# A change to a kernel

A Trainium2 kernel in Tile for eight cores. Each change is traced through the code before it is run; then its result is given, and at the end why.

## The inputs

From the reference program:

~~~python
kernel_name = 'mk_xattn_ffn_d1_seqx_r2_a49de9'
~~~

The reference program's inputs, by name, type and shape, before any split over the cores:

~~~text
x: bfloat16 [2, 2048, 512]
ctx_768: bfloat16 [2, 77, 384]
L0_xattn_Wq: bfloat16 [512, 512]
L0_xattn_Wk: bfloat16 [384, 512]
L0_xattn_Wv: bfloat16 [384, 512]
L0_xattn_Wo: bfloat16 [512, 512]
L0_xattn_bo: bfloat16 [512]
L0_ffn_gate_w: bfloat16 [8, 512]
L0_ffn_w1: bfloat16 [8, 512, 2048]
L0_ffn_w2: bfloat16 [8, 2048, 512]
~~~

## The kernel

This version passes the check below.

~~~python
import numpy as np
import ml_dtypes
import concourse.bass as bass
from concourse import mybir
from concourse.libnrt import (
    PhysicalAddress,
    get_dma_mask_from_physical,
    logical_to_physical_core_id,
    physical_to_logical_core_id,
)
DT = mybir.dt
BF = DT.bfloat16
F32 = DT.float32
I32 = DT.int32
I16 = DT.int16
U32 = DT.uint32
ACT = mybir.ActivationFunctionType
OP = mybir.AluOpType
AX = mybir.AxisListType
ALL8 = ("core_a", "core_b", "hbm")
G = [list(range(8))]
NB, T, D, H, DH, NE, F, NK, CK = 2, 2048, 512, 8, 64, 8, 2048, 77, 384
K = 512
EPS = 1e-5
BIG = 4096.0
STEPS = [2.0**18, 2.0**13, 2.0**8, 2.0**3, 1.0]
def input_shard_spec():
    return {
        "x": (None, ALL8, None),
        "L0_ffn_w1": (ALL8, None, None),
        "L0_ffn_w2": (ALL8, None, None),
    }
def _const_bf():
    p = np.arange(128)
    tri = (p[:, None] < p[None, :]).astype(np.float64) - 1.0
    ones = np.ones((128, 128))
    iota = np.tile(p[None, :].astype(np.float64), (128, 1))
    sel = np.zeros((128, H, NK))
    for h in range(H):
        sel[h, h, :] = -1.0
    vals = np.zeros((128, 16, 2))
    vals[:, :, 0] = np.arange(16)[None, :]
    vals[:, :, 1] = p[:, None]
    parts = [tri, ones, iota, vals.reshape(128, -1)]
    offs = np.cumsum([0] + [q.shape[1] for q in parts])
    bf = ml_dtypes.bfloat16
    return np.eye(128).astype(bf), sel[:8].reshape(8, -1).astype(bf), np.concatenate(parts, 1).astype(bf), [int(o) for o in offs]
def _const_f32():
    rows = []
    for r, s in enumerate(STEPS):
        rows.append(np.arange(32) * s)
    for r, s in enumerate(STEPS):
        rows.append(np.full(32, s))
    rows.append((np.arange(32, dtype=np.int32) * (int(STEPS[0]) << 7)).view(np.float32))
    for r, s in enumerate(STEPS):
        rows.append(np.arange(32) * s - 0.5)
    return np.tile(np.concatenate(rows)[None, :], (128, 1)).astype(np.float32)
def drain(g, n=10**6):
    for _ in range(n):
        if next(g, StopIteration) is StopIteration:
            return False
    return True
def kernel(tc, ins, outs):
    nc = tc.nc
    x, ctx, out = ins["x"], ins["ctx_768"], outs[0]
    id_np, sel_np, cb_np, co = _const_bf()
    cf_np = _const_f32()
    id_d = nc.inline_tensor(id_np, name="idbf")
    sel_d = nc.inline_tensor(sel_np, name="selbf")
    cb_d = nc.inline_tensor(cb_np, name="cbf")
    fold_np = (np.arange(240)[None, :] == 112 + (np.arange(128) % 16)[:, None]).astype(ml_dtypes.bfloat16)
    fold_d = nc.inline_tensor(fold_np, name="foldbf")
    cf_d = nc.inline_tensor(cf_np, name="cf32")
    agd = [nc.dram_tensor(f"agd{b}", [T, D], BF) for b in range(NB)]
    cuts = [[(0, 256), (256, 512)], [(0, 256), (256, 384), (384, 512)]]
    dns = [[nc.dram_tensor(f"dns{b}{h}", [T, c1 - c0], BF) for h, (c0, c1) in enumerate(cuts[b])] for b in range(NB)]
    ET = mybir.EngineType
    with (
        tc.sbuf_pool(name="cst", bufs=1) as cst,
        tc.sbuf_pool(name="wk", bufs=2) as wk,
        tc.psum_pool(name="pb", bufs=5) as pb,
        tc.psum_pool(name="pt", bufs=2) as pt,
        tc.psum_pool(name="ps", bufs=1) as ps,
        tc.manual_schedule(engines={ET.PE, ET.DVE, ET.Activation, ET.Pool, ET.SP}),
    ):
        V_, A_, P_, G_ = nc.vector, nc.scalar, nc.tensor, nc.gpsimd
        identt = cst.tile([128, 128], BF, name="identt")
        selt = cst.tile([128, H * NK], BF, name="selt")
        cb = cst.tile([128, cb_np.shape[1]], BF, name="cb")
        cf = cst.tile([128, cf_np.shape[1]], F32, name="cf")
        xt = cst.tile([128, NB, 2, D], BF, name="xt")
        ctx_t = cst.tile([NK, NB, CK], BF, name="ctx_t")
        wts = cst.tile([128, 16, D], BF, name="wts")
        wq, wkk, wv, wo = wts[:, 0:4], wts[:, 4:7], wts[:, 7:10], wts[:, 10:14]
        bo = cst.tile([128, D], BF, name="bo")
        fold = cst.tile([128, 240], BF, name="fold")
        gw = cst.tile([NE, D], BF, name="gw")
        w1 = cst.tile([128, 4, F], BF, name="w1")
        w2 = cst.tile([128, 16, D], BF, name="w2")
        zt = cst.tile([128, 2, D], BF, name="zt")
        warm = cst.tile([128, 512], BF, name="warm")
        pid = nc.sync.partition_id()
        ident = identt[:]
        tri = cb[:, co[0] : co[1]]
        ones = cb[:, co[1] : co[2]]
        iota = cb[:, co[2] : co[3]]
        vals = cb[:, co[3] : co[4]].rearrange("p (c v) -> p c v", v=2)
        sel = selt[:].rearrange("p (h j) -> p h j", h=H)
        iot = [cf[:, r * 32 : (r + 1) * 32] for r in range(5)]
        first = cf[:, 320:352]
        ioth = [cf[:, 352 + r * 32 : 352 + (r + 1) * 32] for r in range(5)]
        mhalf = cst.tile([128, 2], F32, name="mhalf")
        mxz = cst.tile([128, NB, 2, 128], BF, name="mxz")
        row1 = cst.tile([128, 128], BF, name="row1")
        V_.memset(warm[:], 0.0)
        V_.memset(bo[:], 0.0)
        V_.memset(row1[:], 0.0)
        V_.memset(row1[0:1, :], 1.0)
        V_.memset(mxz[:], 0.0)
        G_.memset(selt[:], 0.0)
        G_.memset(mhalf[:], -0.5)
        kbd = cst.tile([128, NB, 4, 2 * NK], BF, name="kbd")
        v1 = cst.tile([NK, NB, H, DH + 1], BF, name="v1")
        ebase = cst.tile([128, 2, NE], F32, name="ebase")
        G_.memset(kbd[:], 0.0)
        G_.memset(v1[:, :, :, DH : DH + 1], 1.0)
        G_.memset(ebase[:], float(np.e))
        nhalf = cst.tile([128, 128], BF, name="nhalf")
        G_.memset(nhalf[:], -0.5)
        for t in range(2):
            nc.scalar.dma_start(out=xt[:, 0, t], in_=x[0, t * 128 : (t + 1) * 128, :])
        nc.scalar.dma_start(out=identt[:], in_=id_d[:, :])
        nc.sync.dma_start(out=wkk, in_=ins["L0_xattn_Wk"][:, :].rearrange("(t p) f -> p t f", p=128))
        nc.sync.dma_start(out=ctx_t[:], in_=ctx[:, :, :].rearrange("b j c -> j b c"))
        nc.sync.dma_start(out=wq, in_=ins["L0_xattn_Wq"][:, :].rearrange("(t p) f -> p t f", p=128))
        nc.scalar.dma_start(out=selt[0:8], in_=sel_d[:, :])
        nc.sync.dma_start(out=bo[0:1], in_=ins["L0_xattn_bo"][:].unsqueeze(0))
        nc.sync.dma_start(out=wv, in_=ins["L0_xattn_Wv"][:, :].rearrange("(t p) f -> p t f", p=128))
        nc.sync.dma_start(out=gw[:], in_=ins["L0_ffn_gate_w"][:, :])
        nc.sync.dma_start(out=xt[:, 1], in_=x[1].rearrange("(t p) d -> p t d", p=128))
        nc.sync.dma_start(out=wo, in_=ins["L0_xattn_Wo"][:, :].rearrange("(t p) f -> p t f", p=128))
        nc.sync.dma_start(out=cb[:], in_=cb_d[:, :])
        nc.sync.dma_start(out=cf[:], in_=cf_d[:, :])
        for q in range(4):
            nc.sync.dma_start(out=w1[:, q], in_=ins["L0_ffn_w1"][0, q * 128 : (q + 1) * 128, :])
        def warmup(n, pool=None, tag="big"):
            pw = (pool or pb).tile([128, 512], F32, name="pw", tag=tag)
            for _ in range(n):
                P_.matmul(pw[:], lhsT=warm[:, 0:128], rhs=warm[:], start=True, stop=True)
        ctxT = cst.tile([128, 3, NB, NK], BF, name="ctxT")
        def ctx_transposes():
            for b in range(NB):
                p_t = pb.tile([128, 3, 128], BF, name="p_t", tag="big")
                for t in range(3):
                    P_.transpose(p_t[:, t, :NK], ctx_t[:, b, t * 128 : (t + 1) * 128], ident[:NK, :NK])
                A_.copy(ctxT[:, :, b], p_t[:, :, :NK])
        def k_proj():
            for g in range(2):
                pk = (ps if g else pb).tile([128, 2, NB, NK], F32, name="pk", tag="s" if g else "big")
                for i in range(2):
                    for t in range(3):
                        P_.matmul(
                            pk[:, i].rearrange("p b j -> p (b j)"),
                            lhsT=wkk[:, t, (2 * g + i) * 128 : (2 * g + i + 1) * 128],
                            rhs=ctxT[:, t].rearrange("p b j -> p (b j)"),
                            start=t == 0,
                            stop=t == 2,
                        )
                views = [
                    (cp, kbd[lo : lo + 64, :, 2 * g : 2 * g + 2, c : c + NK].rearrange("p b i j -> p i b j"), pk[lo : lo + 64])
                    for cp, lo, c in ((vcp, 0, 0), (acp, 64, NK))
                ]
                for cp, dst, src in views[::-1] if g else views:
                    cp(dst, src)
        def v_proj(b, pool, tag, cp):
            pv = pool.tile([NK, H, DH], F32, name="pv", tag=tag)
            for t in range(3):
                P_.matmul(pv[:].rearrange("p h d -> p (h d)"), lhsT=ctxT[:, t, b], rhs=wv[:, t], start=t == 0, stop=t == 2)
                yield "v"
            cp(v1[:, b, :, 0:DH], pv[:])
        gwT = cst.tile([128, 4, 2, NE], BF, name="gwT")
        gc = cst.tile([NE, 2, D], BF, name="gc")
        gm = cst.tile([NE, 2], F32, name="gm")
        def gate_center():
            A_.activation(gc[:, 1], gw[:], ACT.Copy, accum_out=gm[:, 0:1])
            A_.mul(gm[:, 1:2], gm[:, 0:1], -1.0 / D)
            A_.activation(gc[:, 0], gw[:], ACT.Identity, bias=gm[:, 1:2])
        def gate_low():
            V_.scalar_tensor_tensor(gc[:, 1], gw[:], gm[:, 1:2], gc[:, 0], op0=OP.add, op1=OP.subtract)
        def gw_transposes():
            pg = ps.tile([128, 4, 2, NE], BF, name="pg", tag="s")
            for t in range(4):
                for v in range(2):
                    P_.transpose(pg[:, t, v], gc[:, v, t * 128 : (t + 1) * 128], ident[:NE, :NE])
            A_.copy(gwT[:], pg[:])
        x1 = cst.tile([128, NB, 2, D], F32, name="x1")
        def ln_stats(mv, rs, srcs):
            sts = []
            for src in srcs:
                st = wk.tile([128, 6], F32, name="st", bufs=4)
                V_.bn_stats(st[:], src)
                sts.append(st)
            yield "st"
            for i, st in enumerate(sts):
                V_.bn_aggr(mv[:, i], st[:])
            V_.tensor_scalar(rs, mv[:, :, 1], EPS, None, op0=OP.add)
            G_.tensor_tensor(rs, rs, mhalf[:, : len(sts)], op=OP.pow)
        def transpose_to(dst, src, cp):
            p_t = pt.tile([128, 4, 128], BF, name="p_t4", tag="tr")
            for t in range(4):
                P_.transpose(p_t[:, t], src[:, t * 128 : (t + 1) * 128], ident)
            cp(dst, p_t[:])
        vcp, acp = V_.tensor_copy, A_.copy
        probs, xl2 = {}, {}
        def attention(b):
            pys, sims = [], []
            def residual(t):
                py = pb.tile([128, D], F32, name="py", tag="big")
                P_.matmul(py[:], lhsT=ident, rhs=xt[:, b, t], start=True, stop=False)
                pys.append(py)
            def bias(t):
                P_.matmul(pys[t][:], lhsT=row1[:], rhs=bo[:], start=False, stop=False)
            if b == 0:
                for t in range(2):
                    residual(t)
                yield "py"
            mv = wk.tile([128, 2, 2], F32, name="mv")
            rs = wk.tile([128, 2], F32, name="rs")
            yield from ln_stats(mv[:], rs[:], [xt[:, b, 0], xt[:, b, 1]])
            yield "stats"
            xlT = wk.tile([128, 4, 256], BF, name="xlT")
            xls = []
            for t in range(2):
                xl = wk.tile([128, D], BF, name="xl")
                V_.tensor_scalar(xl[:], xt[:, b, t], mv[:, t, 0:1], rs[:, t : t + 1], op0=OP.subtract, op1=OP.mult)
                xls.append(xl)
            yield "xl"
            for t in range(2) if b == 0 else (1, 0):
                transpose_to(xlT[:, :, t * 128 : (t + 1) * 128], xls[t][:], acp if t == 1 else vcp)
                yield f"xlT{t}"
            yield "xlT"
            nm1 = wk.tile([128, 2], F32, name="nm1")
            V_.tensor_scalar(nm1[:], mv[:, :, 0], -1.0, None, op0=OP.mult)
            qT = wk.tile([128, 4, 256], BF, name="qT")
            mT = wk.tile([128, 256], BF, name="mT")
            mx = mxz[:, b]
            def qproj(i):
                pq = pb.tile([128, 256], F32, name="pq", tag="big")
                for t in range(4):
                    P_.matmul(pq[:], lhsT=wq[:, t, i * 128 : (i + 1) * 128], rhs=xlT[:, t], start=t == 0, stop=t == 3)
                acp(qT[:, i], pq[:])
            def sim(i):
                own = b == 0 and i == 3
                pe_ = (ps if own else pb).tile([NK, 2, 256], F32, name="pe_", tag="s" if own else "big")
                for a in range(2):
                    P_.matmul(pe_[:, a], lhsT=kbd[:, b, i, a * NK : (a + 1) * NK], rhs=qT[:, i], start=a == 0, stop=False)
                sims.append(pe_)
            def rowmax(t, hf):
                psm = pt.tile([128, 4, NK], F32, name="psm", tag="tr")
                for i in range(2):
                    P_.matmul(
                        psm[:, 2 * i : 2 * i + 2].rearrange("p a j -> p (a j)"),
                        lhsT=qT[:, 2 * hf + i, t * 128 : (t + 1) * 128],
                        rhs=kbd[:, b, 2 * hf + i],
                        start=True,
                        stop=True,
                    )
                V_.tensor_reduce(mx[:, t, 4 * hf : 4 * hf + 4], psm[:], axis=AX.X, op=OP.max)
            for i in range(4):
                qproj(i)
                if b == 1:
                    yield f"q{i}"
                elif i == 2:
                    rowmax(0, 0)
            if b == 0:
                rowmax(1, 0)
                sim(0)
                rowmax(0, 1)
                sim(1)
                rowmax(1, 1)
                sim(2)
                yield "mx"
            else:
                yield "q"
                for t in range(2):
                    for hf in range(2):
                        rowmax(t, hf)
                        sim(2 * t + hf)
                        yield f"mx{t}{hf}"
            def max_turn():
                p_m = pt.tile([128, 256], BF, name="p_m", tag="tr")
                for t in range(2):
                    P_.transpose(p_m[:, t * 128 : (t + 1) * 128], mx[:, t], ident)
                acp(mT[:], p_m[:])
            max_turn()
            if b == 0:
                yield "turn"
                sim(3)
            yield "mT"
            eT = []
            for i in range(4):
                for a in range(2):
                    P_.matmul(sims[i][:, a], lhsT=sel[:, 2 * i + a], rhs=mT[:], start=False, stop=a == 1)
                e = wk.tile([NK, 2, 256], BF, name="eT", bufs=4)
                A_.activation(e[:], sims[i][:], ACT.Exp, scale=DH**-0.5)
                eT.append(e)
                yield f"e{i}"
            if b == 1:
                residual(0)
                bias(0)
            yield "exp"
            aT = wk.tile([128, 4, 256], BF, name="aT", bufs=1)
            ats = {}
            def av(i):
                po = pb.tile([128, 2, 2, DH + 1], F32, name="pav", tag="big")
                for t in range(2):
                    for a in range(2):
                        P_.matmul(
                            po[:, t, a], lhsT=eT[i][:, a, t * 128 : (t + 1) * 128], rhs=v1[:, b, 2 * i + a], start=True, stop=True
                        )
                rc = wk.tile([128, 2, 2], F32, name="rc", bufs=4)
                at = wk.tile([128, 2, 2, DH], BF, name="at", bufs=4)
                V_.reciprocal(rc[:], po[:, :, :, DH])
                V_.tensor_tensor(at[:], po[:, :, :, 0:DH], rc[:].unsqueeze(3).to_broadcast([128, 2, 2, DH]), op=OP.mult)
                ats[i] = at
            def turn(i):
                p_t = pt.tile([128, 256], BF, name="p_a", tag="tr")
                for t in range(2):
                    P_.transpose(p_t[:, t * 128 : (t + 1) * 128], ats[i][:, t].rearrange("p a d -> p (a d)"), ident)
                acp(aT[:, i], p_t[:])
            def proj(i):
                for t in range(2):
                    P_.matmul(pys[t][:], lhsT=aT[:, i, t * 128 : (t + 1) * 128], rhs=wo[:, i], start=False, stop=i == 3)
            for i in range(2):
                av(i)
                if b == 0 or i == 1:
                    if b == 1:
                        residual(i)
                    bias(i)
                yield f"av{i}"
            av(2)
            yield "av2"
            turn(0)
            av(3)
            yield "av3"
            turn(1)
            proj(0)
            turn(2)
            yield "aT2"
            proj(1)
            yield "pj1"
            turn(3)
            proj(2)
            yield "aT3"
            proj(3)
            yield "wo"
            if b == 1:
                for t in range(2):
                    acp(x1[:, b, t], pys[t][:])
                yield "x1c"
            src = [x1[:, b, t] if b == 1 else pys[t][:] for t in range(2)]
            xl2[b] = wk.tile([128, 2, D], BF, name="xl2")
            xc = wk.tile([128, 2, D], BF, name="xc", bufs=1)
            mv = wk.tile([128, 2, 2], F32, name="mv2")
            nm = wk.tile([128, 2], F32, name="nm")
            rs = wk.tile([128, 2], F32, name="rs2")
            x2T = wk.tile([128, 4, 256], BF, name="x2T", bufs=1)
            sts = {}
            for t in (1, 0):
                A_.activation(xc[:, 1 - t], src[1 - t], ACT.Identity, bias=nm1[:, 1 - t : 2 - t])
                sts[t] = wk.tile([128, 6], F32, name="st", bufs=4)
                V_.bn_stats(sts[t][:], src[t])
                if b == 0:
                    yield f"st2{t}"
            yield "st2"
            def ln2_scalars():
                for t in (1, 0):
                    V_.bn_aggr(mv[:, t], sts[t][:])
                V_.tensor_scalar(rs[:], mv[:, :, 1], EPS, None, op0=OP.add)
                G_.tensor_tensor(rs[:], rs[:], mhalf[:], op=OP.pow)
                V_.tensor_scalar(nm[:], mv[:, :, 0], -1.0, None, op0=OP.mult)
            ln2_scalars()
            for t in range(2):
                transpose_to(x2T[:, :, t * 128 : (t + 1) * 128], xc[:, t], acp if t == 1 and b == 0 else vcp)
                yield f"x2T{t}"
            yield "x2T"
            psc = ps.tile([128, 2, 2, NE], F32, name="psc", tag="s")
            if b == 0:
                for t in range(2):
                    for i in range(8):
                        P_.matmul(
                            psc[:, t, 0], lhsT=x2T[:, i // 2, t * 128 : (t + 1) * 128], rhs=gwT[:, i // 2, i % 2], start=i == 0, stop=i == 7
                        )
                lg = psc[:, :, 0]
            else:
                for t in range(2):
                    for i in range(4):
                        P_.matmul(
                            psc[:, t].rearrange("p v e -> p (v e)"),
                            lhsT=x2T[:, i, t * 128 : (t + 1) * 128],
                            rhs=gwT[:, i].rearrange("p v e -> p (v e)"),
                            start=i == 0,
                            stop=i == 3,
                        )
                lgs = wk.tile([128, 2, NE], F32, name="lgs")
                lg = lgs[:]
            yield "psc"
            if b == 1:
                A_.copy(lg, psc[:, :, 0])
                V_.tensor_tensor(lg, lg, psc[:, :, 1], op=OP.add)
            def normalize():
                V_.tensor_tensor(nm[:, 1:2], nm[:, 1:2], rs[:, 1:2], op=OP.mult)
                V_.tensor_scalar(xl2[b][:, 0], src[0], nm[:, 0:1], rs[:, 0:1], op0=OP.add, op1=OP.mult)
                A_.activation(xl2[b][:, 1], src[1], ACT.Identity, bias=nm[:, 1:2], scale=rs[:, 1:2])
            if b == 1:
                normalize()
            m8 = wk.tile([128, 2], F32, name="m8")
            s8 = wk.tile([128, 2], F32, name="s8")
            e8 = wk.tile([128, 2, NE], F32, name="e8")
            pp = wk.tile([128, NE, 2], F32, name="pp")
            V_.tensor_reduce(m8[:], lg, axis=AX.X, op=OP.max, negate=True)
            if b == 0:
                V_.tensor_tensor(m8[:], m8[:], rs[:], op=OP.mult)
                for t in range(2):
                    A_.activation(
                        e8[:, t], lg[:, t], ACT.Exp, bias=m8[:, t : t + 1], scale=rs[:, t : t + 1], accum_out=s8[:, t : t + 1]
                    )
            else:
                for t in range(2):
                    V_.tensor_scalar(e8[:, t], lg[:, t], m8[:, t : t + 1], rs[:, t : t + 1], op0=OP.add, op1=OP.mult)
                G_.tensor_tensor(e8[:], ebase[:], e8[:], op=OP.pow)
                V_.tensor_reduce(s8[:], e8[:], axis=AX.X, op=OP.add)
            V_.reciprocal(s8[:], s8[:])
            V_.tensor_tensor(
                pp[:].rearrange("p e t -> p t e"), e8[:], s8[:].unsqueeze(2).to_broadcast([128, 2, NE]), op=OP.mult
            )
            probs[b] = pp
            yield "probs"
            if b == 0:
                normalize()
            for t in range(2 if b == 0 else 0):
                yield f"x1{t}"
                acp(x1[:, b, t], pys[t][:])
            yield "x1"
        V = {b: cst.tile([128, 8, 2], F32, name=f"V{b}") for b in range(NB)}
        def exchange_probs(b):
            with tc.collective(replica_groups=G, shared_outs=[V[b][:]], sems=1) as cc:
                inc = cc.remote_dma_broadcast_einops(V[b][:], probs[b][:], remote_sem=cc.sems[0], rearrange="R p S t -> S p R t")
                cc.wait_inc(cc.sems[0], inc, acquire=[V[b][:]])
        def exchange_rows(b):
            agv = agd[b][:, :].rearrange("(r t p) d -> p r t d", p=128, t=2)
            with tc.collective(replica_groups=G, shared_outs=[agv], sems=1) as cc:
                inc = cc.remote_dma_broadcast_einops(agv, xl2[b][:], remote_sem=cc.sems[0], repeat="R p t d -> S p R t d")
                cc.wait_inc(cc.sems[0], inc, acquire=[agv])
        idx, gate = {}, {}
        def topk(b):
            v = V[b][:].rearrange("p r t -> p (r t)")
            split = b == 0
            cd = 11 if split else 8
            ki = wk.tile([128, 16], I32, name="ki")
            kf = wk.tile([128, 16], F32, name="kf")
            ws = wk.tile([128, 6, 32], F32, name="ws")
            V_.tensor_copy(ws[:, 0:5], cf[:, 160:320].rearrange("p (r c) -> p r c", r=5))
            V_.memset(ws[:, 0, 0:1], 0.0)
            vv = wk.tile([128, 16, 4], BF, name="vv")
            V_.tensor_copy(vv[:, :, 0:2], vals)
            yield "prep"
            V_.tensor_scalar(ki[:], v.bitcast(I32), 7, None, op0=OP.logical_shift_right)
            df = {}
            def differences(r, lo, hi, eng=G_):
                nt = 8 if r == 4 else 32
                if lo == 0:
                    df[r] = wk.tile([128, 16, 32], F32, name=f"df{r}", bufs=1)
                eng.tensor_tensor(
                    df[r][:, lo:hi, :nt],
                    kf[:, lo:hi].unsqueeze(2).to_broadcast([128, hi - lo, nt]),
                    (ioth if split and lo else iot)[r][:, :nt].unsqueeze(1).to_broadcast([128, hi - lo, nt]),
                    op=OP.subtract,
                )
            for r in range(5):
                nt = 8 if r == 4 else 32
                cmp = wk.tile([128, 16, 32], BF, name="cmp")
                signs = split and r > 0
                if r == 0:
                    for c0 in (0, 8):
                        V_.tensor_tensor(
                            cmp[:, c0 : c0 + 8],
                            v[:, c0 : c0 + 8].unsqueeze(2).to_broadcast([128, 8, 32]),
                            first.unsqueeze(1).to_broadcast([128, 8, 32]),
                            op=OP.is_ge,
                        )
                        if c0 == 0:
                            V_.tensor_copy(kf[:], ki[:])
                            differences(1, 0, cd)
                            if not split:
                                differences(1, cd, 16)
                                for r2 in range(2, 5):
                                    differences(r2, 0, 16)
                    if split:
                        differences(1, cd, 16, V_)
                else:
                    for lo, hi in ((0, 6), (6, cd)) if split else ((0, cd),):
                        V_.tensor_scalar(cmp[:, lo:hi, :nt], df[r][:, lo:hi, :nt], ws[:, r, 0:1], None, op0=OP.is_ge)
                    if signs:
                        A_.activation(cmp[:, cd:16, :nt], df[r][:, cd:16, :nt], ACT.Sign, bias=ws[:, r, 0:1], scale=-1.0)
                    else:
                        V_.scalar_tensor_tensor(
                            cmp[:, 0:8, :nt], df[r][:, 8:16, :nt], ws[:, r, 0:1], cmp[:, 0:8, :nt], op0=OP.is_ge, op1=OP.add
                        )
                if r == 0 and not split:
                    V_.tensor_tensor(cmp[:, 0:8], cmp[:, 0:8], cmp[:, 8:16], op=OP.add)
                if r == 0:
                    V_.tensor_copy(vv[:, :, 2], v)
                    V_.tensor_tensor(vv[:, :, 3], v, vv[:, :, 2], op=OP.subtract)
                fold = not split and r in (0, 4)
                if fold:
                    V_.tensor_tensor(cmp[:, 0:4, :nt], cmp[:, 0:4, :nt], cmp[:, 4:8, :nt], op=OP.add)
                yield f"cmp{r}"
                if r == 0 and split:
                    for r2 in range(2, 5):
                        differences(r2, 0, cd)
                        differences(r2, cd, 16)
                pc = ps.tile([128, 32], F32, name="pc", tag="s")
                order = [*range(6), *range(cd, 16), *range(6, cd)] if signs else range(16 if split else 4 if fold else 8)
                for n, j in enumerate(order):
                    P_.matmul(pc[:, :nt], lhsT=nhalf[:] if signs and j >= cd else ones, rhs=cmp[:, j, :nt], start=n == 0, stop=n == len(order) - 1)
                jk = wk.tile([128, 32], F32, name="jk")
                V_.scalar_tensor_tensor(
                    jk[:, :nt],
                    pc[:, :nt],
                    float(K - 64 * (16 - cd) if signs else K),
                    ws[:, r, :nt],
                    op0=OP.is_ge,
                    op1=OP.mult,
                    accum_out=ws[:, r + 1, 0:1],
                )
            th = ws[:, 5, 0:1]
            m = wk.tile([128, 2, 16], BF, name="m")
            V_.tensor_scalar(m[:, 0], kf[:], th, None, op0=OP.is_gt)
            V_.tensor_scalar(m[:, 1], kf[:], th, None, op0=OP.is_equal)
            cs = wk.tile([128, 2, 16], BF, name="cs")
            mf = m[:].rearrange("p a c -> p (a c)")
            V_.tensor_tensor_scan(cs[:].rearrange("p a c -> p (a c)"), ones[:, :32], mf, 0.0, op0=OP.mult, op1=OP.add)
            yield "masks"
            pf = ps.tile([128, 2, 16], F32, name="pf", tag="s")
            pff = pf[:].rearrange("p a c -> p (a c)")
            P_.matmul(pff, lhsT=tri, rhs=mf, start=True, stop=False)
            P_.matmul(pff, lhsT=ones, rhs=cs[:].rearrange("p a c -> p (a c)"), start=False, stop=True)
            s2 = wk.tile([128, 2, 16], F32, name="s2")
            si = wk.tile([128, 16], I16, name="si")
            sp = wk.tile([128, 16], I16, name="sp")
            s_t = wk.tile([128, 16], I16, name="s_t")
            V_.scalar_tensor_tensor(s2[:], pf[:], -BIG, m[:], op0=OP.add, op1=OP.mult)
            V_.scalar_tensor_tensor(si[:], s2[:, 0], BIG, s2[:, 1], op0=OP.add, op1=OP.add)
            V_.tensor_scalar(s_t[:], si[:], 7, None, op0=OP.logical_shift_right)
            V_.tensor_scalar(sp[:], si[:], 127, None, op0=OP.bitwise_and)
            oht = wk.tile([128, 16, 4], BF, name="oht")
            V_.tensor_tensor(
                oht[:],
                iotm[:, 0:4, 0].unsqueeze(1).to_broadcast([128, 16, 4]),
                s_t[:].unsqueeze(2).to_broadcast([128, 16, 4]),
                op=OP.is_equal,
            )
            rh = wk.tile([128, 16, 4, 4], BF, name="rh")
            (G_ if split else V_).tensor_tensor(
                rh[:],
                oht[:].unsqueeze(2).to_broadcast([128, 16, 4, 4]),
                vv[:].unsqueeze(3).to_broadcast([128, 16, 4, 4]),
                op=OP.mult,
            )
            ohp = wk.tile([128, 128, 16], BF, name="ohp", bufs=1)
            for lo, hi in ((0, 8), (8, 12), (12, 16)):
                V_.tensor_tensor(
                    ohp[:, :, lo:hi],
                    iotm[:, :, 0 : hi - lo],
                    sp[:, lo:hi].unsqueeze(1).to_broadcast([128, 128, hi - lo]),
                    op=OP.is_equal,
                )
            yield "ohp"
            po = ps.tile([128, 4, 4], F32, name="po", tag="s")
            for c in range(16):
                P_.matmul(
                    po[:].rearrange("p v t -> p (v t)"),
                    lhsT=ohp[:, :, c],
                    rhs=rh[:, c].rearrange("p v t -> p (v t)"),
                    start=c == 0,
                    stop=c == 15,
                )
            idx[b] = wk.tile([128, 4], U32, name="idx")
            gate[b] = wk.tile([128, 4], F32, name="gate")
            for t in range(4):
                V_.tensor_scalar(
                    idx[b][:, t : t + 1], po[:, 0, t : t + 1], 128.0, po[:, 1, t : t + 1], op0=OP.mult, op1=OP.add
                )
                if b == 0:
                    yield f"idx{t}"
            os_ = wk.tile([128, 4], F32, name="os_")
            V_.tensor_copy(os_[:], po[:, 3])
            V_.tensor_tensor(gate[b][:], po[:, 2], os_[:], op=OP.add)
            yield "idx"
        iotm = cst.tile([128, 128, 8], I16, name="iotm")
        def make_iotm():
            G_.tensor_copy(iotm[:], iota.unsqueeze(2).to_broadcast([128, 128, 8]))
        xinT, xi = {}, {}
        def gather(b, ts=(0, 1, 2, 3)):
            if 0 in ts:
                xinT[b] = wk.tile([128, 4, K], BF, name="xinT")
            for t in ts:
                xi[b, t] = wk.tile([128, D], BF, name="xi", bufs=4)
                G_.indirect_dma_start(
                    out=xi[b, t][:],
                    out_offset=None,
                    in_=agd[b][:, :],
                    in_offset=bass.IndirectOffsetOnAxis(ap=idx[b][:, t : t + 1], axis=0),
                )
        def gather_T(b, t):
            transpose_to(xinT[b][:, :, t * 128 : (t + 1) * 128], xi[b, t][:], vcp)
        def ffn1_tile0(b, hT):
            for g4 in range(4):
                ph = pb.tile([128, 4, 128], F32, name="ph0", tag="big")
                for f in range(4):
                    for t in range(4):
                        P_.matmul(
                            ph[:, f],
                            lhsT=w1[:, t, (g4 * 4 + f) * 128 : (g4 * 4 + f + 1) * 128],
                            rhs=xinT[b][:, t, 0:128],
                            start=t == 0,
                            stop=t == 3,
                        )
                A_.activation(hT[:, g4 * 4 : g4 * 4 + 4, 0:128], ph[:], ACT.Gelu)
                yield "f0"
        def ffn1(b, hT, lo):
            n = K - lo
            for f in range(16):
                ph = pb.tile([128, K], F32, name="ph", tag="big")
                for t in range(4):
                    P_.matmul(ph[:, :n], lhsT=w1[:, t, f * 128 : (f + 1) * 128], rhs=xinT[b][:, t, lo:], start=t == 0, stop=t == 3)
                A_.activation(hT[:, f, lo:], ph[:, :n], ACT.Gelu)
                yield "f1"
        HD = D // 2
        scat = {}
        def scatter(b, h, t, src):
            si = G_.indirect_dma_start(
                out=dns[b][h][:, :],
                out_offset=bass.IndirectOffsetOnAxis(ap=idx[b][:, t : t + 1], axis=0),
                in_=src,
                in_offset=None,
            ).ins
            for o in scat.setdefault((b, h), []):
                tc.declare_no_dep(si, o, reason="an expert's selected tokens are distinct rows")
            scat[b, h].append(si)
        def ffn2(b, hT, h):
            c0, c1 = cuts[b][h]
            for t in range(4):
                ys = wk.tile([128, HD], BF, name="ysh", bufs=8)[:, : c1 - c0]
                p2 = pb.tile([128, c1 - c0], F32, name="p2h", tag="big")
                for f in range(16):
                    P_.matmul(p2[:], lhsT=hT[:, f, t * 128 : (t + 1) * 128], rhs=w2[:, f, c0:c1], start=f == 0, stop=f == 15)
                    if f % 4 == 3:
                        yield "f2"
                if b == 1:
                    A_.activation(ys, p2[:], ACT.Copy, scale=gate[b][:, t : t + 1])
                else:
                    V_.tensor_scalar(ys, p2[:], gate[b][:, t : t + 1], None, op0=OP.mult)
                scatter(b, h, t, ys)
        big = cst.tile([128, 8, 2, D], BF, name="a2")
        ald0 = nc.dram_tensor("ald0", [8, 128, 2, 2, D // 2], BF)
        al0 = ald0[:].rearrange("r p h t d -> p r h t d")
        al1 = wts[:].rearrange("p (r t) d -> p r t d", t=2)
        bigf = big[:].rearrange("p r t d -> p (r t d)")
        a2 = [
            [bigf[:, 16 * c0 : 16 * c1].rearrange("p (r t d) -> p r t d", r=8, t=2) for c0, c1 in cuts[b]] for b in range(NB)
        ]
        fin = cst.tile([128, 2 * D], BF, name="finh")
        fin0 = fin[:].rearrange("p (h t d) -> p h t d", h=2, t=2)
        fin1 = fin[:].rearrange("p (t d) -> p t d", t=2)
        def send_dense(cc, sems, b, h, split, done=None):
            dv = dns[b][h][:, :].rearrange("(s t p) d -> s t p d", s=8, t=2)
            if split:
                for sem, (t, q) in zip(sems, split):
                    inc = cc.remote_dma_broadcast_einops(
                        a2[b][h][q, :, t], dv[:, t, q], remote_sem=sem, local_sem=done, rearrange="R S p d -> S p R d"
                    )
                for sem, (t, q) in zip(sems, split):
                    cc.wait_inc(sem, inc, acquire=[a2[b][h][q, :, t]])
            else:
                inc = cc.remote_dma_broadcast_einops(
                    a2[b][h],
                    dns[b][h][:, :],
                    remote_sem=sems[0],
                    local_sem=done,
                    rearrange="R (S t p) d -> S p R t d",
                    sizes={"S": 8, "t": 2, "p": 128},
                )
                cc.wait_inc(sems[0], inc, acquire=[a2[b][h]])
        def send_rank0(cc, parts, done, arrivals=(), finished=(), own=True):
            for arm in tc.SwitchCoreId([ET.Pool], n=128):
                first = arm.logical - arm.logical % 8
                phys = [logical_to_physical_core_id(first + r, arm.node_id_4, trn_type="TRN2") for r in range(8)]
                pa = PhysicalAddress.from_phys(phys[0], node_id=arm.node_id_4)
                legal = [get_dma_mask_from_physical(p, phys[0]) for p in phys]
                fewest = min(bin(m).count("1") for m in legal)
                common = legal[0]
                for m in legal:
                    common &= m
                same = bin(common).count("1") == fewest
                masks = [m & ~common if same and m & ~common else m for m in legal]
                count = [bin(m).count("1") for m in masks]
                r = arm.logical % 8
                if not own:
                    count[0] = 0
                for sem, dst, src in parts if count[r] else ():
                    cc.remote_dma(
                        dst(r),
                        src,
                        remote_sem=sem[r // 4] if isinstance(sem, tuple) else sem,
                        local_sem=done,
                        pid=pa.pnc,
                        routing_id=pa.rid,
                        dma_engine_mask=masks[r],
                    )
                for n, src in finished if count[r] else ():
                    cc.wait_inc(done, n * count[r], acquire_for_writing=[src])
                for sem, n, acq in arrivals if r == 0 else ():
                    cc.wait_inc(sem, n(count) if callable(n) else n * sum(count), acquire=acq if isinstance(acq, list) else [acq])
        def reduce_tree(b, h, ts):
            v = a2[b][h]
            for n in (4, 2, 1):
                V_.tensor_tensor(v[:, 0:n, ts], v[:, 0:n, ts], v[:, n : 2 * n, ts], op=OP.add)
            dst = fin1[:, ts, slice(*cuts[b][h])] if b == 1 else fin0[:, h, ts]
            V_.tensor_tensor(dst, v[:, 0, ts], x1[:, b, ts, slice(*cuts[b][h])], op=OP.add)
        c0, c1 = cuts[1][2]
        stacked = bigf[:, 16 * c0 : 16 * c1].rearrange("p (t g d) -> p t g d", t=2, g=8)
        def send_stacked(cc, sems, split, done):
            dv = dns[1][2][:, :].rearrange("(s t g p) d -> s t g p d", s=8, t=2, g=8)
            for sem, (t, q) in zip(sems, split):
                gs = slice(q.start // 16, q.stop // 16)
                inc = cc.remote_dma_broadcast_einops(
                    stacked[:, t, gs], dv[:, t, gs], remote_sem=sem, local_sem=done, rearrange="R S g p d -> S (R p) g d"
                )
            for sem, (t, q) in zip(sems, split):
                gs = slice(q.start // 16, q.stop // 16)
                cc.wait_inc(sem, inc, acquire=[stacked[:, t, gs]])
        def reduce_pe(t, q):
            pr = pb.tile([128, c1 - c0], F32, name="pr", tag="big")
            gs = range(q.start // 16, q.stop // 16)
            for g in gs:
                P_.matmul(pr[:], lhsT=fold[:, 112 - 16 * g : 240 - 16 * g], rhs=stacked[:, t, g], start=g == gs[0], stop=g == gs[-1])
            V_.tensor_tensor(fin1[q, t, c0:c1], pr[q], x1[q, 1, t, c0:c1], op=OP.add)
        every = slice(0, 128)
        low, high = slice(0, 64), slice(64, 128)
        def write_out(b, h, ts, last=None, rs=slice(0, 8)):
            ov = out[b].rearrange("(r t p) d -> p r t d", r=8, t=2)
            c = slice(cuts[b][h][0], cuts[b][last or h][1])
            with tc.If(pid == 0):
                for t, q in ts:
                    nc.sync.dma_start(out=ov[q, rs, t, c], in_=al1[q, rs, t, c] if b == 1 else al0[:, :, h, t])
        def until(g, name):
            for s in g:
                if s == name:
                    return
        a0, a1 = attention(0), attention(1)
        warmup(7)
        until(a0, "py")
        warmup(2)
        until(a0, "xl")
        ctx_transposes()
        until(a0, "xlT")
        k_proj()
        until(a0, "mx")
        gate_center()
        v0g = v_proj(0, pt, "tr", acp)
        drain(v0g, 2)
        until(a0, "turn")
        drain(v0g)
        until(a0, "mT")
        until(a1, "st")
        gate_low()
        until(a1, "stats")
        until(a0, "av3")
        until(a1, "xl")
        t0 = topk(0)
        until(t0, "prep")
        until(a0, "st21")
        until(a1, "xlT1")
        v1g = v_proj(1, pb, "big", acp)
        drain(v1g, 3)
        until(a0, "st2")
        gw_transposes()
        until(a0, "x2T0")
        until(a0, "x2T")
        warmup(1)
        until(a1, "xlT0")
        drain(v1g)
        until(a1, "xlT")
        until(a0, "psc")
        warmup(1)
        until(a0, "probs")
        make_iotm()
        G_.memset(zt[:], 0.0)
        exchange_probs(0)
        until(a1, "q")
        until(a0, "x10")
        until(t0, "cmp0")
        exchange_rows(0)
        until(t0, "cmp1")
        until(a1, "mx00")
        warmup(1, pt, "tr")
        until(a0, "x11")
        until(t0, "cmp2")
        until(a1, "mx01")
        warmup(1, pt, "tr")
        until(a0, "x1")
        until(t0, "cmp3")
        until(a1, "mx10")
        warmup(1, pt, "tr")
        until(t0, "cmp4")
        until(a1, "mx11")
        warmup(1, pt, "tr")
        until(t0, "masks")
        until(a1, "mT")
        until(t0, "ohp")
        until(a1, "exp")
        until(a1, "av0")
        until(t0, "idx0")
        gather(0, (0,))
        for t in range(1, 4):
            until(a1, f"av{t}")
            until(t0, f"idx{t}")
            gather(0, (t,))
        G_.memset(w2[:, :, 0:1], 0.0)
        nc.sync.dma_start(out=fold[:], in_=fold_d[:, :])
        for q in range(4):
            nc.sync.dma_start(out=w2[:, q * 4 : (q + 1) * 4], in_=ins["L0_ffn_w2"][0, q * 512 : (q + 1) * 512, :].rearrange("(t p) d -> p t d", p=128))
        until(a1, "aT3")
        until(t0, "idx")
        hT0 = wk.tile([128, 16, K], BF, name="hT")
        gather_T(0, 0)
        until(a1, "x1c")
        until(a1, "st2")
        f0 = ffn1_tile0(0, hT0)
        drain(f0, 1)
        gather_T(0, 1)
        drain(f0, 1)
        until(a1, "x2T0")
        gather_T(0, 2)
        drain(f0, 1)
        until(a1, "x2T")
        gather_T(0, 3)
        drain(f0)
        def zero(b):
            V_.memset(zt[:, b, 0:1], 0.0)
            for h, (c0, c1) in enumerate(cuts[b]):
                w = c1 - c0
                nc.sync.dma_start(
                    out=dns[b][h][:, :].rearrange("(p s) d -> p (s d)", p=128).rearrange("p (s d) -> p s d", d=D),
                    in_=zt[:, b].unsqueeze(1).to_broadcast([128, 16 * w // D, D]),
                )
        def other():
            yield 0.7
            until(a1, "x1")
            exchange_probs(1)
            t1 = topk(1)
            until(t1, "cmp0")
            exchange_rows(1)
            zero(0)
            yield 8.6
            waits = {"masks": 0.9, "ohp": 2.7}
            for nm in t1:
                yield waits.get(nm, 1.3)
            gather(1)
            clock["gathered"] = True
            yield 4.6
            for t in range(4):
                gather_T(1, t)
                yield 0.5
            zero(1)
        o = other()
        clock = {"now": 0.0, "due": next(o), "gathered": False}
        def drive(f, unit, n=10**6, until_gathered=False):
            while n and not (until_gathered and clock["gathered"]) and drain(f, 1):
                n -= 1
                clock["now"] += unit
                while clock["now"] >= clock["due"]:
                    clock["due"] = clock["now"] + next(o, 1e9)
        drive(ffn1(0, hT0, 128), 0.79)
        hT1 = wk.tile([128, 16, K], BF, name="hT")
        with tc.collective(replica_groups=G, shared_outs=[big[:], ald0[:]], sems=5) as cc:
            s = cc.sems
            def p2p(h, sem, **kw):
                send_rank0(cc, [(sem, lambda r: al0[:, r, h], fin0[:, h])], s[1], arrivals=[(sem, 1, al0[:, :, h])], **kw)
            drive(ffn2(0, hT0, 0), 0.525)
            f = ffn2(0, hT0, 1)
            drive(f, 0.525, 13)
            send_dense(cc, s[0:1], 0, 0, False)
            drive(f, 0.525)
            drain(o)
            send_dense(cc, s[2:3], 0, 1, False)
            f = ffn1(1, hT1, 0)
            reduce_tree(0, 0, 0)
            reduce_tree(0, 0, 1)
            p2p(0, s[3])
            write_out(0, 0, ((0, every), (1, every)))
            reduce_tree(0, 1, 0)
            reduce_tree(0, 1, 1)
            p2p(1, s[4], finished=[(2, fin[:])])
            write_out(0, 1, ((0, every), (1, every)))
            drain(f)
            drain(ffn2(1, hT1, 0))
        with tc.collective(replica_groups=G, shared_outs=[big[:], wts[:]], sems=18) as cc:
            s = cc.sems
            both = slice(0, 2)
            def part(h, t, sem, q=every):
                c = slice(*cuts[1][h])
                return sem, lambda r: al1[q, r, t, c], fin1[q, t, c]
            def landed(h, t, sem, n=1, q=every):
                return sem, n, al1[q, 1:, t, slice(*cuts[1][h])]
            f = ffn2(1, hT1, 1)
            drain(f, 12)
            send_dense(cc, s[0:2], 1, 0, ((0, every), (1, every)), done=s[2])
            drain(f)
            f = ffn2(1, hT1, 2)
            drain(f, 9)
            reduce_tree(1, 0, 0)
            c0_ = slice(*cuts[1][0])
            near, far = slice(0, 4), slice(4, 8)
            send_rank0(
                cc,
                [part(0, 0, (s[17], s[3]))],
                s[4],
                [(s[17], lambda n: sum(n[1:4]), al1[:, 1:4, 0, c0_])],
                own=False,
            )
            drain(f, 4)
            send_dense(cc, s[5:6], 1, 1, False, done=s[2])
            drain(f)
            reduce_tree(1, 0, 1)
            send_rank0(cc, [part(0, 1, s[3])], s[4], [
                (s[3], lambda n: sum(n[4:]) + sum(n), [al1[:, 4:, 0, c0_], al1[:, 1:, 1, c0_]]),
            ], own=False)
            acp(al1[:, 0, :, 0:256], fin1[:, :, 0:256])
            write_out(1, 0, ((0, every),), rs=near)
            reduce_tree(1, 1, both)
            send_rank0(cc, [part(1, t, s[6]) for t in range(2)], s[4], [landed(1, both, s[6], 2)], own=False)
            acp(al1[:, 0, :, 256:384], fin1[:, :, 256:384])
            pieces = ((0, slice(0, 32)), (0, slice(32, 64)), (0, high), (1, low), (1, high))
            send_stacked(cc, s[7:12], pieces, s[2])
            write_out(1, 0, ((1, every),))
            write_out(1, 0, ((0, every),), rs=far)
            warmup(18)
            for t, q in pieces:
                reduce_pe(t, q)
                acp(al1[q, 0, t, 384:512], fin1[q, t, 384:512])
            last = pieces
            send_rank0(
                cc,
                [part(2, t, s[12 + i], q) for i, (t, q) in enumerate(last)],
                s[4],
                [landed(2, t, s[12 + i], 1, q) for i, (t, q) in enumerate(last)],
                [(9, fin[:])],
                own=False,
            )
            write_out(1, 1, last, 2)
            cc.wait_inc(
                s[2],
                8 * G_.remote_dma_broadcast_local_sem_inc,
                acquire_for_writing=[d[:, :] for d in dns[1]],
                block_collective=True,
            )
~~~

## The check

Each version is built for the chip and then run in the instruction-level simulator with its race detector on. The run must end, and the outputs must be finite and agree with the reference within bounds. A version can fail by a data race, a semaphore race, a deadlock, NaN or inf, wrong values, a read of memory that it has not written, or a refusal by the build. The simulator fills memory that was never written with NaN and refuses most reads of bytes that still belong to an earlier tile. Tile gives a tile its slot at its first write; tiles of one tag take their slots in the order in which the code first writes them, while other ready work may be reordered; a deadlock over slots is found when the kernel is built.

## Change 1, to the kernel above

~~~diff
--- before.py
+++ after.py
@@ -548,7 +548,7 @@
             P_.matmul(pff, lhsT=ones, rhs=cs[:].rearrange("p a c -> p (a c)"), start=False, stop=True)
             s2 = wk.tile([128, 2, 16], F32, name="s2")
             si = wk.tile([128, 16], I16, name="si")
-            sp = wk.tile([128, 16], I16, name="sp")
+            sp = wk.tile([128, 16], F32, name="sp")
             s_t = wk.tile([128, 16], I16, name="s_t")
             V_.scalar_tensor_tensor(s2[:], pf[:], -BIG, m[:], op0=OP.add, op1=OP.mult)
             V_.scalar_tensor_tensor(si[:], s2[:, 0], BIG, s2[:, 1], op0=OP.add, op1=OP.add)
@@ -568,20 +568,15 @@
                 vv[:].unsqueeze(3).to_broadcast([128, 16, 4, 4]),
                 op=OP.mult,
             )
-            ohp = wk.tile([128, 128, 16], BF, name="ohp", bufs=1)
-            for lo, hi in ((0, 8), (8, 12), (12, 16)):
-                V_.tensor_tensor(
-                    ohp[:, :, lo:hi],
-                    iotm[:, :, 0 : hi - lo],
-                    sp[:, lo:hi].unsqueeze(1).to_broadcast([128, 128, hi - lo]),
-                    op=OP.is_equal,
-                )
+            ohp = wk.tile([128, 16, 128], BF, name="ohp", bufs=1)
+            for c in range(16):
+                V_.tensor_scalar(ohp[:, c], iota, sp[:, c : c + 1], None, op0=OP.is_equal)
             yield "ohp"
             po = ps.tile([128, 4, 4], F32, name="po", tag="s")
             for c in range(16):
                 P_.matmul(
                     po[:].rearrange("p v t -> p (v t)"),
-                    lhsT=ohp[:, :, c],
+                    lhsT=ohp[:, c],
                     rhs=rh[:, c].rearrange("p v t -> p (v t)"),
                     start=c == 0,
                     stop=c == 15,
~~~

### Trace

1. The hunks in order.
   - Hunk 1: `sp` changes from `[128, 16] I16` to `[128, 16] F32`. It has pool `wk`, default tag `sp`, and 2 slots. Its writer `V_.tensor_scalar(sp[:], si[:], 127, None, op0=OP.bitwise_and)` is unedited, so its output dtype changes with the tile.
   - Hunk 2: `ohp` goes from `[128, 128, 16]` to `[128, 16, 128]` BF, still `bufs=1`. Three `tensor_tensor` compares against `iotm` become sixteen `tensor_scalar` compares of `iota` with the `[128, 1]` scalar `sp[:, c : c + 1]`.
   - Hunk 2, PE part: `lhsT=ohp[:, :, c]` becomes `lhsT=ohp[:, c]`. PSUM tile `po`, its tag `s`, the `start`/`stop` flags and the yields do not change. No explicit semaphore is touched.

2. Space. `ohp` is 128·16·2 = 4096 bytes per partition before and after. `sp` goes from 32 to 64 bytes in each of two slots, a growth of 64 bytes at most before padding. No PSUM tile is added, so space is no issue.

3. Layout of `ohp`. Does any consumer still use the old index order? The only reader is the sixteen-trip matmul loop.
   - Trip c=0 reads `ohp[:, 0]`, 128 contiguous bf16 columns.
   - Trip 7 reads elements 896..1023, and trip 15 reads 1920..2047.
   - The writer of trip c fills `ohp[:, c]`, the same range.
   - Stationary is 128×128 and moving is `rh[:, c]`, 16 columns, giving a `[128, 16]` result in `po`. The shapes agree, and `start=c == 0` and `stop=c == 15` still bracket one group.

4. Are all bytes of `ohp` written before PE reads them? The sixteen writes cover 16·128 columns, and Tile derives the read-after-write waits. With `bufs=1`, `topk(1)` first writes its `ohp` after `topk(0)`'s matmuls. Those are issued under `until(t0, "idx0")`, long before `topk(1)` begins in `other()`, so no slot cycle arises.

5. New operand `iota`. It is `cb[:, co[2] : co[3]]`, 128 columns loaded by `nc.sync.dma_start(out=cb[:], in_=cb_d[:, :])`, with values 0..127 in every row. All are exact in bf16. Its DMA comes well before `topk`, and `make_iotm()` already reads it. The in-place slice is SBUF, starts at partition 0 and is bf16, so it is legal for VectorE.

6. New scalar operand `sp[:, c : c + 1]`. It is a per-partition fp32 scalar starting at partition 0. The Trainium skill's page on DVE scalar operands allows a pointer scalar of any 1/2/4-byte dtype, converted to fp32 on load. A stale same-engine read is a known danger on this engine for a scalar just written; here Tile tracks the dependency from the write of `sp`, and several VectorE instructions lie between. The compare form itself closes as legal.

7. What values does `sp` hold now? The source is `V_.scalar_tensor_tensor(si[:], s2[:, 0], BIG, s2[:, 1], op0=OP.add, op1=OP.add)`.
   - A selected token at position 5 gives s2 = 5−4096, and si = 5 as int16.
   - Position 300 gives 300.
   - An unselected token gives s2 = 0 and si = 4096.
   
   The mask 127 then yields 5, 44 and 0. Before the change these were int16 bits read by an arithmetic `is_equal`, which converted them to 5.0, 44.0 and 0.0.

8. Does `bitwise_and` convert its integer result to fp32 on the way out? The Trainium skill, on raw-bit mode of the DVE, states that in bit-vector mode the stream converters pass raw bits: a 16-bit stream is zero-extended into the 32-bit lane, and the lane's bits are written back. With a 4-byte output the word stored is 0x00000005, not 0x40A00000. As fp32 that is a subnormal of about 7e-45. For 44 it is 0x0000002C, also a subnormal.

9. The rest of the code keeps these roles apart. `V_.tensor_scalar(ki[:], v.bitcast(I32), 7, None, op0=OP.logical_shift_right)` shifts into an I32 tile, and a separate `V_.tensor_copy(kf[:], ki[:])` makes the fp32 numbers. `s_t` stays I16 and is converted by the arithmetic `is_equal` that reads it. Only `sp` now joins a bitwise operation to an fp32 output, and no conversion sits between that write and its reader.

10. The consequence in the compare. Trip c compares iota 0.0..127.0 with the scalar.
    - For raw bits 5, no element equals 7e-45, so the row is all zero.
    - If the subnormal were flushed to 0 instead, column 0 would match, which is also wrong for position 5.
    - For raw bits 0 (positions 0, 128, 256 and 384, and unselected tokens), column 0 matches. Unselected tokens have s_t = 4096>>7 = 32, so their `oht` is zero and they add nothing.

11. Downstream, with subnormals kept, only `po` partition 0 gets values for t = 0..3. Partitions 1..127 hold zeros. So `idx` = 0·128 + 0 = 0 and `gate` = 0 for 508 of the 512 slots. With a flush, all 128 positions of a slot group would sum into partition 0 and indices could run far beyond 2047.

12. In the kept case the gather reads token row 0 for those slots, which is in bounds and finite. `ffn2` multiplies by gate 0, and scatters put zeros in row 0. The dense buffer keeps `zero(b)`'s zeros at nearly every selected token. `write_out` then emits x1 plus almost no expert contribution, which is finite and wrong.

13. Could duplicate rows turn into another fault first? `tc.declare_no_dep(si, o, reason="an expert's selected tokens are distinct rows")` removes order among scatters, and all four now hit row 0. A detector that follows run-time indices could report that, but the wrong indices already stand in `po` before it. Whether the detector does so is not shown.

14. Could the build refuse an integer-to-fp32 bitwise operation? The skill's statements give the conversion behaviour but no refusal of this dtype pair, and the printed lines hold no such check. It stays a live alternative, as does a simulator that casts the result numerically, in which case the one-hot would be right.

15. Weighing. Layout, space, ordering, `iota` and the scalar operand all close. The fault lies in the unedited `bitwise_and` line, whose fp32 output receives raw integer bits. The one-hot rows then vanish for every position not a multiple of 128, so routing loses nearly all tokens in both batches on every schedule. The forecast is finite output that disagrees with the reference, with a build refusal of the mixed dtypes second.

Verdict before the run: it gives wrong values (chance of passing: 27 in 100).

### Result

The version was refused by the build.

~~~text
AssertionError: tensor_scalar: the bit-vector op pair op0=bitwise_and, op1=bypass needs in0 and out of the same dtype, got in0 dt.int16 and out dt.float32 (the compiler back end: "TSP bitVec op cannot do cast, so input/output dtype must match")
~~~

## Trying a fix

Steps 8 and 9 found the line and step 14 kept the refusal open: `V_.tensor_scalar(sp[:], si[:], 127, None, op0=OP.bitwise_and)` reads int16 `si` as in0 and writes `sp`, now float32, while op0=bitwise_and with op1=bypass may not cast. The repair tried here masks in int16, then converts by an arithmetic copy.

~~~diff
--- before.py
+++ after.py
@@ -554,5 +554,6 @@
             V_.scalar_tensor_tensor(si[:], s2[:, 0], BIG, s2[:, 1], op0=OP.add, op1=OP.add)
             V_.tensor_scalar(s_t[:], si[:], 7, None, op0=OP.logical_shift_right)
-            V_.tensor_scalar(sp[:], si[:], 127, None, op0=OP.bitwise_and)
+            V_.tensor_scalar(si[:], si[:], 127, None, op0=OP.bitwise_and)
+            V_.tensor_copy(sp[:], si[:])
             oht = wk.tile([128, 16, 4], BF, name="oht")
             V_.tensor_tensor(
~~~

The mask now runs from int16 to int16, and the copy turns 0..127 into exact fp32 numbers for the sixteen compares. Masking `si` in place is safe because `s_t` takes its shift first and nothing later reads the unmasked value. No tile or PSUM slot is added. The remaining risk is a second refusal, of the bf16 compare with a float32 scalar, which the first one would have hidden. That is unlikely, so a pass is expected. Chance of passing: 91 in 100.

The patched version passed the check.

The pass confirms that masking in `I16` and converting with `tensor_copy` cures the refusal, and that the forecast's second refusal, of the bf16 compare with a float32 scalar, does not occur; the patched version was not run on a chip. It adds one VectorE instruction, gives up the unmasked `si`, and keeps both hunks. No other place needs mending: the two shifts already keep one dtype.

## Why change 1 failed

The rule that decides comes from the message: a bit-vector op pair on VectorE's `tensor_scalar` cannot cast, so input and output must share a dtype. Before the change `si` and `sp` were both `I16`, which protected the line, and the `int16` result was converted only by the arithmetic `is_equal` that read it.

On a chip. The build refuses this version, so no program exists and nothing reaches a chip.

The trace in hindsight. Steps 7 to 10 found the right line and the right clash, an int16 input against an fp32 output of `bitwise_and`. Step 14 then kept a refusal only as an alternative: "The skill's statements give the conversion behaviour but no refusal of this dtype pair". It took not having found such a rule as a sign against a refusal, and step 15 ranked wrong values first. The raw-bit mode that step 8 cites already implied that no cast can happen, so an operand pair that asks for one gave reason to expect a build refusal. Step 8 also stretches its source: the page says that the low 16 bits of a uint16 stream are written back, and the word of a 4-byte output is the step's own inference. The kernel before the change keeps input and output in one dtype at each of its bitwise or shift writes: `si` to `s_t`, `si` to `sp`, and `v.bitcast(I32)` to `ki`.

The stored words of step 8, the compares of step 10 and all of steps 11 to 13 describe runs that never existed. The layout, space, `iota` and scalar-operand checks agree with the patched version, which keeps those lines. Step 6 miscounts, however: between the write of `sp` and its first reader lie not several VectorE instructions but one in `topk(0)`, where `rh` runs on GpSimd, and two in `topk(1)`; the order rests on Tile's dependency.

To carry over. When a tile's dtype changes, look at every unedited writer and reader of it: a VectorE `tensor_scalar` with a bit-vector op (a bitwise op or a logical shift) needs the same input and output dtype, or the build refuses it.
